# A change to a kernel

A Trainium2 kernel in raw Bass. Each change is traced through the code before it is run; then its result is given, and at the end why.

## The inputs

From the reference program:

~~~python
kernel_name = 'mk_lm_tower_d2_tok_ids4096_r4_b8214f'
~~~

The reference program's inputs, by name, type and shape:

~~~text
x: int32 [2, 1024]
L0_tok_dim_embedding: float32 [50257, 8]
L0_tok_compatibility: float32 [8, 8]
L0_attn_Wq: float32 [1024, 1024]
L0_attn_Wk: float32 [1024, 256]
L0_attn_Wv: float32 [1024, 256]
L0_attn_Wo: float32 [1024, 1024]
L0_ffn_W_base: float32 [1024, 1024]
L0_ffn_b_base: float32 [1024]
L0_ffn_W_router: float32 [8, 1024]
L0_ffn_A: float32 [8, 16, 1024]
L0_ffn_B: float32 [8, 1024, 16]
L1_attn_Wq: float32 [1024, 1024]
L1_attn_Wk: float32 [256, 1024]
L1_attn_Wv: float32 [256, 1024]
L1_attn_Wo: float32 [1024, 1024]
L1_ffn_A: float32 [8, 16, 1024]
L1_ffn_B: float32 [8, 1024, 16]
L1_ffn_Wr: float32 [8, 1024]
L1_ffn_br: float32 [8]
~~~

## The kernel

This version passes the check below. Parts that the changes do not touch are left out, as marked.

~~~python
from contextlib import ExitStack
from itertools import count
import concourse.bass as bass
from concourse import mybir
ALU = mybir.AluOpType
ACT = mybir.ActivationFunctionType
AX_X = mybir.AxisListType.X
F32 = mybir.dt.float32
BF16 = mybir.dt.bfloat16
I32 = mybir.dt.int32
U32 = mybir.dt.uint32
ds = bass.ds
P = 128
B = 2
T = 1024
D = 1024
NT = B * T // P
TT = T // P
# ... lines 19 to 31 left out
C = 8
NE = 8
R = 16
ER = NE * R
SCALE = float(DH) ** -0.5
EPS = 1e-5
# ... lines 38 to 48 stand in the diff
    return [(a, min(size, n - a)) for a in range(0, n, size)]
def over_tiles(eng, step, peeled=1):
    for j in range(peeled):
        step(j, j % 2, j == 0, False)
    with eng.Fori(0, (NT - 1 - peeled) // 2) as r:
# ... lines 54 to 56 left out
def inv_sqrt(nc, dve, x, x_half, tmp, y, steps=3):
    nc.vector.tensor_scalar(y.bitcast(I32), x.bitcast(I32), -0.5, float(0x5F3759DF), ALU.mult, ALU.add)
    dve.drain()
    for _ in range(steps):
# ... lines 61 to 79 left out
def token_map(nc, ids, embedding, compat, const, h_dram):
    with ExitStack() as ctx:
        sb = lambda n, s, d=F32: ctx.enter_context(nc.sbuf_tensor(n, s, d))
        ps = lambda n, s: ctx.enter_context(nc.psum_tensor(n, s, F32))
        sem = lambda n: ctx.enter_context(nc.semaphore(n))
        idx = sb("tok_idx", [P, NT], I32)
        rows = sb("tok_rows", [P, NT, C])
        prob = sb("tok_prob", [P, NT, C])
        top = sb("tok_top", [P, NT])
        total = sb("tok_total", [P, NT])
# ... lines 90 to 96 left out
        ids_in, const_in, rows_in = sem("t_ids_in"), sem("t_const_in"), sem("t_rows_in")
        shifted, exped, prob_ready = sem("t_shifted"), sem("t_exped"), sem("t_prob_ready")
        pT_done, pT_ready, pc_done, pc_ready = sem("t_pT_done"), sem("t_pT_ready"), sem("t_pc_done"), sem("t_pc_ready")
        map_done, h_ready, stored = sem("t_map_done"), sem("t_h_ready"), [sem(f"t_stored{k}") for k in range(4)]
        with nc.Block() as block:
            @block.gpsimd
            def _(pool):
                pool.dma_start(idx[:, :], ids).then_inc(ids_in, 16)
                pool.wait_ge(ids_in, 16)
                for j in range(NT):
                    nc.gpsimd.indirect_dma_start(
                        out=rows[:, j, :], out_offset=None, in_=embedding,
                        in_offset=bass.IndirectOffsetOnAxis(ap=idx[:, j:j + 1].bitcast(U32), axis=0),
                    ).then_inc(rows_in, 16)
            @block.sync
            def _(sp):
                sp.dma_start(ident[:, :], const["ident"]).then_inc(const_in, 16)
                sp.dma_start(cmat[:, :], compat).then_inc(const_in, 16)
                for j in range(NT):
                    sp.wait_ge(h_ready, j + 1)
                    sp.dma_start(h_dram[j * P:(j + 1) * P, :], hout[:, j % 4, :]).then_inc(stored[j % 4], 16)
                for k in range(4):
                    sp.wait_ge(stored[k], 16 * (NT // 4))
            @block.vector
            def _(dve):
                dve.wait_ge(rows_in, 16 * NT)
                nc.vector.tensor_reduce(top[:, :], rows[:, :, :], AX_X, ALU.max)
                dve.drain()
                nc.vector.tensor_tensor(prob[:, :, :], rows[:, :, :], top[:, :].unsqueeze(2).to_broadcast([P, NT, C]),
                                        ALU.subtract).then_inc(shifted, 1)
                dve.wait_ge(exped, 1)
                nc.vector.tensor_reduce(total[:, :], rows[:, :, :], AX_X, ALU.add)
                dve.drain()
                nc.vector.reciprocal(top[:, :], total[:, :])
                dve.drain()
                nc.vector.tensor_tensor(prob[:, :, :], rows[:, :, :], top[:, :].unsqueeze(2).to_broadcast([P, NT, C]),
                                        ALU.mult).then_inc(prob_ready, 1)
                for q in range(4):
                    dve.wait_ge(pT_done, q + 1)
                    nc.vector.tensor_copy(pT[:, q * BANK:(q + 1) * BANK],
                                          ps_t[0:C, q * BANK:(q + 1) * BANK]).then_inc(pT_ready, 1)
                for q in range(4):
                    dve.wait_ge(pc_done, q + 1)
                    nc.vector.tensor_copy(pcT[:, q * BANK:(q + 1) * BANK],
                                          ps_t[0:C, q * BANK:(q + 1) * BANK]).then_inc(pc_ready, 1)
            @block.tensor
            def _(pe):
                pe.wait_ge(const_in, 32)
                pe.wait_ge(prob_ready, 1)
                for j in range(NT):
                    m = nc.tensor.transpose(ps_t[0:C, j * P:(j + 1) * P], prob[:, j, :], ident[:, :])
                    if j % 4 == 3:
                        m.then_inc(pT_done, 1)
                for q in range(4):
                    pe.wait_ge(pT_ready, q + 1)
                    nc.tensor.matmul(ps_t[0:C, q * BANK:(q + 1) * BANK], cmat[:, :], pT[:, q * BANK:(q + 1) * BANK],
                                     start=True, stop=True).then_inc(pc_done, 1)
                pe.wait_ge(pc_ready, 4)
                for j in range(NT):
                    if j >= 2:
                        pe.wait_ge(h_ready, j - 1)
                    for a, n in chunks(T):
                        s0 = (j // TT) * T + a
                        m = nc.tensor.matmul(ps_h[:, j % 2, a:a + n], pcT[:, j * P:(j + 1) * P], pT[:, s0:s0 + n],
                                             start=True, stop=True)
                    m.then_inc(map_done, 1)
            @block.scalar
            def _(act):
                act.wait_ge(shifted, 1)
                nc.scalar.activation(rows[:, :, :], prob[:, :, :], ACT.Exp).then_inc(exped, 1)
                for j in range(NT):
                    act.wait_ge(map_done, j + 1)
                    if j >= 4:
                        act.wait_ge(stored[j % 4], 16 * (j // 4))
                    nc.scalar.activation(hout[:, j % 4, :], ps_h[:, j % 2, :], ACT.Tanh,
                                         scale=0.5).then_inc(h_ready, 1)
NUMBERS = count()
def wait_alone(eng, sem, value, met, met_value):
    if isinstance(value, int):
        eng.wait_ge(sem, value)
        return
    with eng.register(f"target_{next(NUMBERS)}") as target:
        eng.reg_mov(target, value)
        eng.wait_ge(met, met_value)
        eng.wait_ge(sem, target)
def project(nc, tag, w_in, use, w_dram, const, h_dram, qk_dram, v_dram):
    with ExitStack() as ctx:
        sb = lambda n, s, d=F32: ctx.enter_context(nc.sbuf_tensor(tag + n, s, d))
        ps = lambda n, s: ctx.enter_context(nc.psum_tensor(tag + n, s, F32))
        sem = lambda n: ctx.enter_context(nc.semaphore(tag + n))
# ... lines 187 to 202 left out
        const_in = sem("const_in")
# ... lines 204 to 213 left out
        with nc.Block() as block:
            @block.sync
            def _(sp):
                for j in range(2):
                    sp.dma_start(h[:, j, :], h_dram[j * P:(j + 1) * P, :]).then_inc(h_in[j], 16)
                sp.dma_start(ident[:, :], const["ident"]).then_inc(const_in, 16)
                sp.dma_start(rope[:, :, :], const["rope"].rearrange("p (a c) -> p a c", a=2)).then_inc(const_in, 16)
                for k in range(KD):
                    sp.dma_start(w[:, k, :], w_dram[k * P:(k + 1) * P, :]).then_inc(w_in[k], 16)
                def load(j, par):
                    wait_alone(sp, hn_ready, j + 1, const_in, 32)
                    h_at = j * P + 2 * P
                    sp.dma_start(h[:, par, :], h_dram[ds(h_at, P), :]).then_inc(h_in[par], 16)
                def store_v(j, par):
                    wait_alone(sp, v_ready, j + 1, const_in, 32)
# ... lines 229 to 231 left out
                def store_qk(j, par):
                    wait_alone(sp, qkT_ready, j * NQ + NQ, const_in, 32)
# ... lines 234 to 253 left out
            def _(pe):
# ... lines 255 to 293 left out
                pe.wait_ge(const_in, 32)
# ... lines 295 to 299 left out
            def _(act):
                def row_evac(j, par):
                    act.wait_ge(hT_done, j + 1)
                    if not (isinstance(j, int) and j < 2):
                        act.wait_ge(qkv_done, j * 3 - 3)
                    for a, n in chunks(D):
                        m = nc.scalar.copy(hT[:, par, a:a + n], ps_h[:, a:a + n])
                    m.then_inc(hT_ready, 1)
                def qk_evac(j, par):
                    for t, (a, n) in enumerate(TURNS):
                        act.wait_ge(qkT_done, j * NQ + (t + 1))
                        nc.scalar.copy(qkT[:, par, a:a + n], ps_qk[:, t % 3, 0:n]).then_inc(qkT_ready, 1)
                def step(j, par, first, last):
                    if not last:
                        row_evac(j + 1, 1 - par)
                    if not first:
                        if not (isinstance(j, int) and j < 3):
                            stored(j - 1, 1 - par, qk_out)
                        qk_evac(j - 1, 1 - par)
                def stored(j, par, sems):
                    act.wait_ge(sems[par], (j - par) * 8)
                row_evac(0, 0)
                step(0, 0, True, False)
                step(1, 1, False, False)
                step(2, 0, False, False)
                with act.Fori(0, (NT - 4) // 2) as r:
                    for c in (3, 4):
                        step(r * 2 + c, c % 2, False, False)
                step(NT - 1, (NT - 1) % 2, False, True)
                stored(NT - 1, (NT - 1) % 2, qk_out)
                qk_evac(NT - 1, (NT - 1) % 2)
            @block.gpsimd
            def _(pool):
                def step(j, par, first, last):
                    x = rot[:, par, :]
                    hi, mid, lo = (part[:, par, k * QK:(k + 1) * QK] for k in range(SPLITS))
                    if not (isinstance(j, int) and j < 2):
                        pool.wait_ge(qkT_done, j * NQ - NQ)
                    wait_alone(pool, rope_done, j * 3 + 3, const_in, 32)
                    nc.gpsimd.tensor_copy(hi, x)
                    pool.drain()
                    nc.gpsimd.tensor_tensor(x, x, hi, ALU.subtract)
                    pool.drain()
                    nc.gpsimd.tensor_copy(mid, x)
                    pool.drain()
                    nc.gpsimd.tensor_tensor(lo, x, mid, ALU.subtract).then_inc(parts_ready, 1)
                step(0, 0, True, False)
                step(1, 1, False, False)
                with pool.Fori(0, (NT - 4) // 2) as r:
                    for c in (2, 3):
                        step(r * 2 + c, c % 2, False, False)
                step(NT - 2, 0, False, False)
                step(NT - 1, 1, False, True)
            @block.vector
            def _(dve):
# ... lines 355 to 363 left out
                def rotate(j, par, n):
# ... lines 365 to 380 left out
                    nc.vector.tensor_tensor(rot[:, par, a:e], rot[:, par, a:e], half[:, n, 0:e - a],
                                            ALU.add).then_inc(rope_done, 1)
# ... lines 383 to 390 left out
                dve.wait_ge(const_in, 32)
# ... lines 392 to 400 left out
def load_queries_keys(sp, gi, q, k, qk_dram, arrived, wait=None):
# ... lines 402 to 405 left out
    for x in range(2):
        for r in range(4):
# ... lines 408 to 410 left out
            sp.dma_start(k[rows, x, :], qk_dram[ds(k_at + K_PARTS[x][r] * QK, DH), ds(t_at, T)]).then_inc(arrived, 16)
def load_values(sp, gi, v, v_dram, arrived, wait=None):
# ... lines 413 to 416 left out
    sp.dma_start(v, v_dram[:, ds(v_at, TT * DH)]).then_inc(arrived, 16)
def store_outputs(sp, gi, o, o_dram, done, wait):
# ... lines 419 to 421 left out
    sp.dma_start(o_dram.rearrange("(j p) c -> p j c", p=P)[:, ds(j_at, TT), ds(c_at, P)], o).then_inc(done, 16)
def store_turned(sp, gi, o, o_dram, done, wait):
# ... lines 424 to 426 left out
    sp.dma_start(o_dram[ds(c_at, P), ds(t_at, T)], o).then_inc(done, 16)
# ... lines 428 to 430 left out
def attention(nc, const, qk_dram, v_dram, o_dram):
# ... lines 432 to 436 left out
    SPU = 2 * G
    STEPS = UNITS * SPU
    WIDE = TT + 1
    SHARES = {i: [(0, i + 1)] if i < 4 else [(0, (i + 1) // 2), ((i + 1) // 2, i + 1 - (i + 1) // 2)] for i in range(TT)}
# ... lines 441 to 443 left out
    def plan():
        n, steps = 0, []
        for u in range(UNITS):
            for i in PAIRED[u % UPG]:
                for m in range(G):
                    mine = [(n + c, a, w) for c, (a, w) in enumerate(SHARES[i])]
# ... lines 450 to 452 left out
    PLAN = plan()
    with ExitStack() as ctx:
        sb = lambda n, s, d=F32: ctx.enter_context(nc.sbuf_tensor("a0_" + n, s, d))
        ps = lambda n, s: ctx.enter_context(nc.psum_tensor("a0_" + n, s, F32))
        sem = lambda n: ctx.enter_context(nc.semaphore("a0_" + n))
# ... lines 458 to 461 left out
        prob = sb("prob", [P, 2, T])
        probT = sb("probT", [P, 2, G, WIDE * P])
        shift = sb("shift", [P, 4])
        total, inv = sb("total", [P, 2, SPU]), sb("inv", [P, 2, SPU])
# ... lines 466 to 469 left out
        const_in, const_ready = sem("const_in"), sem("const_ready")
        group_in = [sem("group_in0"), sem("group_in1")]
        s_done, shift_ready, exp_done, t_done = sem("s_done"), sem("shift_ready"), sem("exp_done"), sem("t_done")
# ... lines 473 to 483 left out
        with nc.Block() as block:
            @block.sync
            def _(sp):
                sp.dma_start(ident[:, :], const["ident"]).then_inc(const_in, 16)
                sp.dma_start(bias_f[:, :], const["causal"]).then_inc(const_in, 16)
                for x in range(2):
                    load_queries_keys(sp, x, q[:, x, :, :, :], k[:, x, :, :], qk_dram, group_in[x])
                    load_values(sp, x, v[:, x, :], v_dram, group_in[x])
                def store(gi, x, it):
                    store_turned(sp, gi, o[:, x, :], o_dram, o_out[x],
                                 lambda: wait_alone(sp, o_ready, it * UNITS + (x + 1) * UPG, const_in, 32))
                with sp.Fori(0, LOOPS - 1) as it:
                    for x in range(2):
                        store(it * 2 + x, x, it)
                        load_queries_keys(sp, it * 2 + (2 + x), q[:, x, :, :, :], k[:, x, :, :], qk_dram, group_in[x],
                                          lambda: wait_alone(sp, o_out[x], it * 16 + 16, const_in, 32))
                        load_values(sp, it * 2 + (2 + x), v[:, x, :], v_dram, group_in[x])
                for x in range(2):
                    store(GROUPS - 2 + x, x, LOOPS - 1)
                for x in range(2):
                    sp.wait_ge(o_out[x], 16 * LOOPS)
            @block.tensor
            def _(pe):
                pe.wait_ge(const_ready, 1)
                def body(at, first, last):
                    def scores(s):
                        u, i, m, mine = PLAN[s % STEPS]
# ... lines 511 to 513 left out
                        wait_met(pe, exp_done, at(STEPS, s - 1))
# ... lines 515 to 526 left out
                    def turn(s):
                        u, i, m, mine = PLAN[s]
                        pe.wait_ge(exp_done, at(STEPS, s + 1))
# ... lines 530 to 567 left out
            def _(pool):
                def body(at, first, last):
                    for u in range(UNITS):
                        wait_alone(pool, inv_ready, at(UNITS, u + 1), const_in, 32)
                        nc.gpsimd.tensor_copy(inv_wide[:, u % 2, :].rearrange("p (s c) -> p s c", c=DH),
                                              inv[:, u % 2, :].unsqueeze(2).to_broadcast([P, SPU, DH])).then_inc(wide_ready, 1)
                over_pairs(pool, body)
            @block.scalar
            def _(act):
                def body(at, first, last):
                    def exps(s):
                        u, i, m, mine = PLAN[s % STEPS]
# ... lines 580 to 586 left out
                        nc.scalar.activation(prob[:, s % 2, 0:w], ps_s[:, s % 2, 0:w], ACT.Exp,
                                             bias=shift[:, s % 4:s % 4 + 1],
                                             accum_out=total[:, u % 2, j:j + 1]).then_inc(exp_done, 1)
                    def evac(s):
                        u, i, m, mine = PLAN[s]
# ... lines 592 to 613 left out
            def _(dve):
                dve.wait_ge(const_in, 32)
                nc.vector.tensor_copy(ident_b[:, :], ident[:, :])
                nc.vector.tensor_copy(bias_b[:, :], bias_f[:, :]).then_inc(const_ready, 1)
                def body(at, first, last):
                    def maxima(s):
                        u, i, m, mine = PLAN[s % STEPS]
# ... lines 621 to 624 left out
                    def evac(s):
                        u, i, m, mine = PLAN[s]
# ... lines 627 to 633 left out
                    def invert(u):
                        dve.wait_ge(exp_done, at(STEPS, (u + 1) * SPU))
                        nc.vector.reciprocal(inv[:, u % 2, :], total[:, u % 2, :]).then_inc(inv_ready, 1)
                    def normalise(u):
# ... lines 638 to 640 left out
                        nc.vector.tensor_tensor(
                            o[:, x, :].rearrange("p (i c) -> p i c", c=P)[:, low:high + 1:high - low, :],
                            ps_o[:, u % 2, 0:2 * P].rearrange("p (i c) -> p i c", c=P),
                            invT[:, u % 2, :].rearrange("p (i c) -> p i c", c=P), ALU.mult).then_inc(o_ready, 1)
# ... lines 645 to 654 left out
                    if last:
# ... lines 656 to 658 left out
def kept_attention(nc, const, qk_dram, v_dram, o_dram):
    PAIRS = B * H // 2
    PPG = G // 2
    TILES = [(m, i) for m in range(2) for i in range(TT)]
    RANKED = [(m, i) for m, i in TILES if i]
# ... lines 664 to 669 stand in the diff
        sem = lambda n: ctx.enter_context(nc.semaphore("a1_" + n))
        ident, bias_f = sb("ident", [P, P]), sb("bias_f", [P, P])
        ident_b, bias_b = sb("ident_b", [P, P], BF16), sb("bias_b", [P, P], BF16)
        table = sb("table", [P, 5, NS])
        iota = sb("iota", [P, 8])
        q, k, v = sb("q", [P, 2, G, T], BF16), sb("k", [P, 2, T], BF16), sb("v", [P, TT * DH])
        x = sb("x", [P, 2, 2 * SEG])
# ... lines 677 to 686 stand in the diff
        state = sb("state", [P, 2, 4, NS])
        bracket = sb("bracket", [P, 2, 2, 2, NS])
# ... lines 689 to 695 stand in the diff
        fail, failT = sb("fail", [P, 32]), sb("failT", [P, 32])
        fail2, fail2T, flag, any_flag = sb("fail2", [P, 32]), sb("fail2T", [P, 32]), sb("flag", [P, 32], I32), sb("any", [P, 1], I32)
        quadrants = sb("quadrants", [1, 4], I32)
        best, floor = sb("best", [P, 8]), sb("floor", [P, 1])
        ps_s, ps_t, ps_o = ps("ps_s", [P, 2, 2 * BANK]), ps("ps_t", [P, 3, BANK]), ps("ps_o", [P, 2 * TT, DH])
        const_in, const_ready = sem("const_in"), sem("const_ready")
        qk_in, v_in, o_out = sem("qk_in"), sem("v_in"), sem("o_out")
# ... lines 703 to 708 stand in the diff
        def stages(s):
            return dict(score=s + 1 < PAIRS, search=0 <= s < PAIRS, keep=0 <= s - 1 < PAIRS, value=0 <= s - 2 < PAIRS)
        ALL = dict(score=True, search=True, keep=True, value=True)
        FIRST_LOOP, LOOPS = 4, (PAIRS - 6) // 2
        def over_slots(eng, slot):
            for s in range(-1, FIRST_LOOP):
                slot(s, s % 2, stages(s))
            with eng.Fori(0, LOOPS) as r:
                for c in (0, 1):
                    slot(r * 2 + (FIRST_LOOP + c), c, ALL)
            for s in range(FIRST_LOOP + 2 * LOOPS, PAIRS + 2):
                slot(s, s % 2, stages(s))
        def share(seq, part, parts):
            return seq[len(seq) * part // parts:len(seq) * (part + 1) // parts]
        with nc.Block() as block:
            @block.sync
            def _(sp):
                sp.dma_start(ident[:, :], const["ident"]).then_inc(const_in, 16)
                sp.dma_start(bias_f[:, :], const["causal"]).then_inc(const_in, 16)
                sp.dma_start(table[:, :, :], const["search"].rearrange("p (a n) -> p a n", a=5)).then_inc(const_in, 16)
                sp.dma_start(iota[:, :], const["iota"][:, 0:8]).then_inc(const_in, 16)
                load_queries_keys(sp, 0, q[:, :, :, :], k[:, :, :], qk_dram, qk_in)
                load_values(sp, 0, v[:, :], v_dram, v_in)
                def load_next(g):
                    load_queries_keys(sp, g + 1, q[:, :, :, :], k[:, :, :], qk_dram, qk_in,
                                      lambda: wait_alone(sp, s_done, g * (4 * TT) + 4 * TT, const_in, 64))
                def group(g, ahead, more):
                    if ahead:
                        load_next(g + 1)
                    store_outputs(sp, g, o[:, :, :], o_dram, o_out,
                                  lambda: wait_alone(sp, o_ready, g * PPG + PPG, const_in, 64))
                    wait_alone(sp, o_out, g * 16 + 16, const_in, 64)
                    if more:
                        load_values(sp, g + 1, v[:, :], v_dram, v_in)
                load_next(0)
                with sp.Fori(0, B * HKV - 2) as g:
                    group(g, True, True)
                group(B * HKV - 2, False, True)
                group(B * HKV - 1, False, False)
            @block.tensor
            def _(pe):
                pe.wait_ge(const_ready, 1)
                def slot(s, par, st):
                    def scores(n):
# ... lines 753 to 755 left out
                        if not (isinstance(s, int) and s < 0 and n < 2):
                            pe.wait_ge(x_ready, (s + 1) * (2 * TT) + (n - 1))
# ... lines 758 to 765 left out
                    def turn(n, m, i, a, w):
                        if not (isinstance(s, int) and s == 2 and n < 3):
                            pe.wait_ge(probT_ready, (s - 2) * NC + (n - 2))
                        for c in range(0, w, P):
                            at = ps_seg(m, i) + a + c
                            mm = nc.tensor.transpose(ps_t[:, n % 3, c:c + P], prob[:, par, at:at + P], ident[:, :])
                        mm.then_inc(turn_done, 1)
                    def values(n):
                        m, i = TILES[n]
                        last = [c for c in CH if c[1:3] == (m, i)][-1][0]
                        pe.wait_ge(probT_ready, (s - 2) * NC + (last + 1))
                        for b in range(i + 1):
                            mm = nc.tensor.matmul(ps_o[:, n, :], probT[:, n % 2, b * P:(b + 1) * P],
                                                  v[:, b * DH:(b + 1) * DH], start=(b == 0), stop=(b == i))
                        mm.then_inc(pv_done, 1)
# ... lines 781 to 790 stand in the diff
                            if n:
                                values(n - 1)
                        values(2 * TT - 1)
                    if st["score"]:
                        for n in range(2 * TT):
                            scores(n)
                over_slots(pe, slot)
            @block.scalar
            def _(act):
                def slot(s, par, st):
                    def evac(n, m, i, a, w):
                        tile = TILES.index((m, i))
# ... lines 803 to 809 stand in the diff
                        if st["value"]:
                            for k, c in enumerate(CH):
                                if min(after[k], EVAC_PASSES * NS - 1) == step:
                                    evac(*c)
# ... lines 814 to 825 stand in the diff
                        ins.then_inc(signs_done, 1)
                        evacs(p * NS + NS - 1)
                    def exps(n, y):
                        m, i = TILES[n]
                        at, w = ps_seg(m, i), (i + 1) * P
                        if i:
                            ins = nc.scalar.activation(prob[:, y, at:at + w], x[:, y, at:at + w], ACT.Exp,
                                                       bias=shift[:, y, n:n + 1])
                        else:
# ... lines 835 to 841 stand in the diff
                        else:
                            for n in range(NS):
                                evacs(p * NS + n)
                        if st["search"] and p in EXPS:
                            if p == 2 and not (isinstance(s, int) and s < 2):
# ... lines 847 to 853 stand in the diff
                nc.vector.tensor_copy(ident_b[:, :], ident[:, :])
                nc.vector.tensor_copy(bias_b[:, :], bias_f[:, :]).then_inc(const_ready, 1)
                nc.vector.memset(fail[:, :], 0.0)
                nc.vector.memset(fail2[:, :], 0.0)
                nc.vector.memset(floor[:, :], MASKED)
                dve.drain()
                quantile, per_sign, aim, sign_low, sign_high = (table[:, k_, :] for k_ in range(5))
                for z in range(2):
                    for c in (1, 3):
                        nc.vector.tensor_copy(state[:, z, c, :], aim)
                def slot(s, par, st):
                    y = 1 - par
                    t, signs = state[:, par, 0, :], state[:, par, 2, :]
                    def start(z):
# ... lines 868 to 896 left out
                        nc.vector.tensor_tensor(t0, tmp[:, :], bracket[:, z, 1, 0, :], ALU.min).then_inc(t_ready, 1)
                    def narrow(p):
                        low, span_t, span_s = bracket[:, par, 0, :, :], span[:, 0, :], span[:, 1, :]
                        dve.wait_ge(signs_done, s * PASSES + (p + 1))
# ... lines 901 to 908 left out
                        if p == 0:
# ... lines 910 to 916 left out
                            nc.vector.tensor_tensor(new[:, :], new[:, :], low[:, 0, :], ALU.max)
                        else:
                            dve.drain()
                            nc.vector.tensor_tensor(span[:, :, :], low, bracket[:, par, 1, :, :], ALU.subtract)
                            nc.vector.tensor_tensor(new[:, :], low[:, 1, :], aim, ALU.subtract)
                            nc.vector.tensor_scalar(open_[:, :], miss2[:, :], 7.2 ** 2, None, ALU.is_gt)
                            dve.drain()
                            nc.vector.reciprocal(rs[:, :], span_s)
                            nc.vector.tensor_tensor(new[:, :], new[:, :], span_t, ALU.mult)
                            dve.drain()
                            nc.vector.tensor_tensor(new[:, :], new[:, :], rs[:, :], ALU.mult)
# ... lines 928 to 959 stand in the diff
                        dve.drain()
                        nc.vector.tensor_tensor(pick[:, :, :], hot[:, :, :], nine[:, :, 0:8], ALU.mult)
                        dve.drain()
                        nc.vector.tensor_reduce(limit[:, :], pick[:, :, :], AX_X, ALU.add)
                        nc.vector.tensor_tensor(hot[:, :, :], hot[:, :, :], nine[:, :, 1:9], ALU.mult)
                        dve.drain()
# ... lines 966 to 971 stand in the diff
                        nc.vector.transpose(failT[:, :], fail[:, :])
                        dve.drain()
                        nc.vector.tensor_reduce(fail2[:, 0:1], failT[:, :], AX_X, ALU.max)
                        dve.drain()
                        nc.vector.transpose(fail2T[:, :], fail2[:, :])
# ... lines 977 to 988 left out
                    def select_exactly(n):
                        m, i = RANKED[n]
                        at, w = ps_seg(m, i), (i + 1) * P
                        left, lost = below[:, 0, 0:w], below[:, 1, 0:w].bitcast(I32)
                        nc.vector.tensor_copy(left, x[:, y, at:at + w])
                        dve.drain()
                        with dve.Fori(0, KEEP // 8):
                            nc.vector.max(best[:, :], left)
                            dve.drain()
                            nc.vector.match_replace(out=left, in_to_replace=best[:, :], in_values=left,
# ... lines 999 to 1016 stand in the diff
                                                       accum_out=total[:, y, n:n + 1]).then_inc(prob_ready, 1)
                    def fetch(n):
# ... lines 1019 to 1024 stand in the diff
                        for first in tiles[::2]:
                            if st["keep"]:
                                for n in (first, first + 1):
                                    keep(n)
                                dve.drain()
                            if st["score"]:
                                for n in (first, first + 1):
                                    fetch(n)
                    def normalise():
                        dve.wait_ge(pv_done, (s - 2) * (2 * TT) + 2 * TT)
                        nc.vector.reciprocal(inv[:, :], total[:, par, :])
                        dve.drain()
                        for m in range(2):
                            c = (2 * par + m) * DH
                            ins = nc.vector.tensor_tensor(
                                o[:, :, c:c + DH], ps_o[:, m * TT:(m + 1) * TT, :],
                                inv[:, m * TT:(m + 1) * TT].unsqueeze(2).to_broadcast([P, TT, DH]), ALU.mult)
# ... lines 1042 to 1062 stand in the diff
                        if p == 4 and st["score"]:
# ... lines 1064 to 1070 stand in the diff
                over_slots(dve, slot)
def mixture(nc, tag, w_in, use, wo_dram, ar_dram, b_dram, base_dram, bias_dram, const, h_dram, o_dram, out_dram, turned):
    top2 = base_dram is not None
    AR = ER + NE
    with ExitStack() as ctx:
        sb = lambda n, s, d=F32: ctx.enter_context(nc.sbuf_tensor(tag + n, s, d))
        ps = lambda n, s: ctx.enter_context(nc.psum_tensor(tag + n, s, F32))
        sem = lambda n: ctx.enter_context(nc.semaphore(tag + n))
# ... lines 1079 to 1084 left out
        bias = sb("bias", [P, D if top2 else NE])
# ... lines 1086 to 1092 left out
        top, neg, total, inv = sb("top", [P, 1]), sb("neg", [P, 1]), sb("total", [P, 1]), sb("inv", [P, 1])
        weight = sb("weight", [P, NE])
        expd, best, at, at_f = sb("expd", [P, NE]), sb("best", [P, 8]), sb("at", [P, 8], U32), sb("at_f", [P, 2])
# ... lines 1096 to 1098 left out
        const_in, rest_in = sem("const_in"), sem("rest_in")
# ... lines 1100 to 1103 left out
        neg_ready, exp_done, low_ready = sem("neg_ready"), sem("exp_done"), sem("low_ready")
        lowT_done, lowT_ready, y_done, y_ready = sem("lowT_done"), sem("lowT_ready"), sem("y_done"), sem("y_ready")
        ab_loads = 4
        with nc.Block() as block:
            @block.sync
            def _(sp):
# ... lines 1110 to 1118 left out
                sp.dma_start(ident[:, :], const["ident"]).then_inc(const_in, 16)
# ... lines 1120 to 1122 left out
                sp.dma_start(bias[:, :], bias_dram.partition_broadcast(P)).then_inc(rest_in, 16)
# ... lines 1124 to 1127 left out
                def store(j, par, at):
                    wait_alone(sp, y_ready, j + 1, const_in, 16)
                    sp.dma_start(out_dram[ds(at, P), :],
                                 y[:, par, :]).then_inc(y_out[par], 16)
                def step(j, par):
                    next_at, at = j * P + 2 * P, j * P
                    if turned:
                        wait_alone(sp, wo_done, j * 2 + 2, const_in, 16)
                    else:
                        wait_alone(sp, oT_done, j + 1, const_in, 16)
# ... lines 1138 to 1148 left out
            def _(pe):
# ... lines 1150 to 1220 left out
                pe.wait_ge(const_in, 16)
# ... lines 1222 to 1230 left out
            def _(act):
# ... lines 1232 to 1247 left out
                def step(j, par, first, last):
# ... lines 1249 to 1253 left out
                    nc.scalar.activation(expd[:, :], logit[:, :], ACT.Exp, bias=neg[:, :],
                                         accum_out=total[:, :]).then_inc(exp_done, 1)
# ... lines 1256 to 1263 left out
            def _(dve):
# ... lines 1265 to 1277 left out
                def route(j, par):
# ... lines 1279 to 1286 left out
                    nc.vector.tensor_scalar(neg[:, :], top[:, :], -1.0, None, ALU.mult).then_inc(neg_ready, 1)
                    dve.wait_ge(exp_done, j + 1)
# ... lines 1289 to 1314 left out
                    nc.vector.tensor_tensor(low[:, :].rearrange("p (e r) -> p e r", r=R),
                                            ps_a[:, 0:ER].rearrange("p (e r) -> p e r", r=R),
                                            mix[:, :].unsqueeze(2).to_broadcast([P, NE, R]),
                                            ALU.mult).then_inc(low_ready, 1)
                def finish(j, par):
# ... lines 1320 to 1325 left out
                    nc.vector.tensor_tensor(y[:, par, :], ps_y[:, :], h[:, par, :], ALU.add).then_inc(y_ready, 1)
# ... lines 1327 to 1336 left out
def constants():
# ... lines 1338 to 1351 left out
    for _ in range(40):
# ... lines 1353 to 1357 left out
    search = np.stack([z, -0.5 / slope, columns - 2 * AIM, columns - 2 * keys, columns], axis=1)
    search = search.reshape(P, 5 * NS).astype(np.float32)
# ... lines 1360 to 1409 left out
~~~

## The check

Each version is built for the chip and then run in the instruction-level simulator with its race detector on. The run must end, and the outputs must be finite and agree with the reference within bounds. A version can fail by a data race, a semaphore race, a deadlock, NaN or inf, wrong values, a read of memory that it has not written, or a refusal by the build. The simulator fills memory that was never written with NaN and refuses most reads of bytes that still belong to an earlier tile. The race detector takes semaphore waits and drains, with what follows from them, as order. Queue order serves between TensorE's matmuls and transposes, except in the row-tile case below; on another engine it does not order a compute instruction's write after an earlier compute instruction's read, whatever the distance. It also counts as data races, when nothing orders them, two engines on one PSUM bank and 32-partition quadrant, reads included; two matmuls from different row tiles of one tiling mode into one bank and quadrant; and two Pool instructions in which different Q7 cores both read or both write the same 16 partitions, the cores being counted from each operand's start partition. A wait on an engine's compute instruction covers its earlier compute instructions. Most reads of SBUF or PSUM bytes last written under another tensor's name are refused, padding included.

## Change 1, to the kernel above

~~~diff
--- before.py
+++ after.py
@@ -38,11 +38,15 @@
 LORA = 2.0
 KEEP = 128
 AIM = KEEP - 3.5
-MASKED = -1e30
+MASKED = -1e18
 TAKEN = -3e38
 SEG = TT * (TT + 1) // 2 * P
 NS = 2 * (TT - 1)
 PASSES = 5
+WIDE = 2.0 ** 116
+STEEP = 2.0 ** 64
+ALL_KEPT = -1e17
+FP8 = mybir.dt.float8e4
 def off(i):
     return P * i * (i + 1) // 2
 def chunks(n, size=BANK):
@@ -664,6 +668,9 @@
     CH = [(n, m, i, a, w) for n, (m, i, a, w) in enumerate(
         (m, i, a, w) for m, i in TILES for a, w in chunks((i + 1) * P))]
     NC = len(CH)
+    EARLY = [n for n, (m, i) in enumerate(TILES) if m == 0 or i == 0]
+    LATE = [n for n, (m, i) in enumerate(TILES) if m == 1 and i]
+    NE0, NL = len(EARLY), len(LATE)
     with ExitStack() as ctx:
         sb = lambda n, s, d=F32: ctx.enter_context(nc.sbuf_tensor("a1_" + n, s, d))
         ps = lambda n, s: ctx.enter_context(nc.psum_tensor("a1_" + n, s, F32))
@@ -677,10 +684,10 @@
         prob = sb("prob", [P, 2, 2 * SEG])
         probT = sb("probT", [P, 2, T])
         o = sb("o", [P, TT, G * DH])
-        sign = sb("sign", [P, SEG], BF16)
-        above = sb("above", [P, 2, T], BF16)
+        sign, last = sb("sign", [P, SEG], FP8), sb("last", [P, 2 * SEG], FP8)
         below = sb("below", [P, 2, T])
         top, shift = sb("top", [P, 2, 2 * TT]), sb("shift", [P, 2, 2 * TT])
+        late_shift = sb("late_shift", [P, NL])
         total, inv = sb("total", [P, 2, 2 * TT]), sb("inv", [P, 2 * TT])
         stats, mv = sb("stats", [P, NS, 6]), sb("mv", [P, NS, 2])
         var, var_h, tmp, rs, dev = (sb(n, [P, NS]) for n in ("var", "var_h", "tmp", "rs", "dev"))
@@ -689,7 +696,7 @@
         side = sb("side", [P, 2, NS], I32)
         span, new, open_ = sb("span", [P, 2, NS]), sb("new", [P, NS]), sb("open", [P, NS], I32)
         miss, miss2 = sb("miss", [P, NS]), sb("miss2", [P, NS])
-        exact = sb("exact", [P, NS])
+        over, off_aim, steep = sb("over", [P, NS]), sb("off_aim", [P, NS]), sb("steep", [P, NS])
         rank, nine = sb("rank", [P, NS]), sb("nine", [P, NS, 9])
         hot, pick = sb("hot", [P, NS, 8]), sb("pick", [P, NS, 8])
         limit, follow = sb("limit", [P, NS]), sb("follow", [P, NS])
@@ -703,6 +710,7 @@
         s_done, x_ready = sem("s_done"), sem("x_ready")
         t_ready, signs_done = sem("t_ready"), sem("signs_done")
         exp_done, prob_ready = sem("exp_done"), sem("prob_ready")
+        limit_ready, masked, late_done = sem("limit_ready"), sem("masked"), sem("late_done")
         turn_done, probT_ready, pv_done, o_ready = sem("turn_done"), sem("probT_ready"), sem("pv_done"), sem("o_ready")
         def ps_seg(m, i):
             return m * SEG + off(i)
@@ -781,10 +789,12 @@
                     if st["value"]:
                         if par == 0:
                             pe.wait_ge(v_in, (s - 2) * 8 + 16)
-                        pe.wait_ge(prob_ready, (s - 2) * NS + NS)
+                        pe.wait_ge(prob_ready, (s - 2) * (TT - 1) + (TT - 1))
                         if not (isinstance(s, int) and s == 2):
                             pe.wait_ge(o_ready, s - 2)
                         for n in range(2 * TT):
+                            if n == LATE[0]:
+                                pe.wait_ge(late_done, (s - 2) * NL + NL)
                             for c in CH:
                                 if c[1:3] == TILES[n]:
                                     turn(*c)
@@ -803,7 +813,8 @@
                         act.wait_ge(turn_done, (s - 2) * NC + (n + 1))
                         nc.scalar.copy(probT[:, tile % 2, a:a + w], ps_t[:, n % 3, 0:w]).then_inc(probT_ready, 1)
                     EVAC_PASSES = 2
-                    counted = [sum(2 + i for _, i in (RANKED * EVAC_PASSES)[:k]) for k in range(EVAC_PASSES * NS + 1)]
+                    counted = [sum(2 + i for _, i in (RANKED * EVAC_PASSES)[:k]) + 20 * (k // NS)
+                               for k in range(EVAC_PASSES * NS + 1)]
                     moved = [sum(c[4] for c in CH[:k]) for k in range(NC)]
                     after = [sum(f * moved[-1] < g * counted[-1] for f in counted[1:]) for g in moved]
                     def evacs(step):
@@ -814,12 +825,13 @@
                     def count(p):
                         if p == 0:
                             act.drain()
-                        act.wait_ge(t_ready, s * PASSES + (p + 1))
+                        wait_alone(act, t_ready, s * PASSES + (p + 1), const_in, 64)
                         for n, (m, i) in enumerate(RANKED):
                             at, w = ps_seg(m, i), (i + 1) * P
                             if n == TT - 1:
                                 act.drain()
-                            ins = nc.scalar.activation(sign[:, off(i):off(i) + w], x[:, par, at:at + w], ACT.Sign, scale=-1.0,
+                            to = last[:, at:at + w] if p == PASSES - 1 else sign[:, off(i):off(i) + w]
+                            ins = nc.scalar.activation(to, x[:, par, at:at + w], ACT.Sign, scale=-1.0, saturate=False,
                                                        bias=state[:, par, 0, n:n + 1], accum_out=state[:, par, 2, n:n + 1])
                             if n < NS - 1:
                                 evacs(p * NS + n)
@@ -835,7 +847,15 @@
                             ins = nc.scalar.activation(prob[:, y, at:at + w], x[:, y, at:at + w], ACT.Exp,
                                                        bias=shift[:, y, n:n + 1], accum_out=total[:, y, n:n + 1])
                         ins.then_inc(exp_done, 1)
-                    EXPS = {2: range(0, TT + 3), 3: range(TT + 3, 2 * TT)}
+                    def late_exps():
+                        for k, n in enumerate(LATE):
+                            m, i = TILES[n]
+                            at, w = ps_seg(m, i), (i + 1) * P
+                            act.wait_ge(masked, (s - 1) * NL + (k + 1))
+                            nc.scalar.activation(prob[:, 1 - par, at:at + w], prob[:, 1 - par, at:at + w], ACT.Exp,
+                                                 bias=late_shift[:, k:k + 1],
+                                                 accum_out=total[:, 1 - par, n:n + 1]).then_inc(late_done, 1)
+                    EXPS = {2: EARLY[:6], 3: EARLY[6:]}
                     for p in range(PASSES):
                         if st["search"]:
                             count(p)
@@ -847,7 +867,28 @@
                                 act.wait_ge(o_ready, s - 1)
                             for n in EXPS[p]:
                                 exps(n, par)
+                    if st["keep"]:
+                        late_exps()
                 over_slots(act, slot)
+            @block.gpsimd
+            def _(pool):
+                def slot(s, par, st):
+                    y = 1 - par
+                    def mask(n):
+                        m, i = TILES[n]
+                        r = RANKED.index((m, i))
+                        at, w = ps_seg(m, i), (i + 1) * P
+                        gap = prob[:, y, at:at + w]
+                        nc.gpsimd.tensor_scalar(gap, x[:, y, at:at + w], STEEP, steep[:, r:r + 1], ALU.mult, ALU.add)
+                        pool.drain()
+                        nc.gpsimd.tensor_scalar(gap, gap, 0.0, TAKEN, ALU.min, ALU.max)
+                        pool.drain()
+                        nc.gpsimd.tensor_tensor(gap, gap, x[:, y, at:at + w], ALU.add).then_inc(masked, 1)
+                    if st["keep"]:
+                        wait_alone(pool, limit_ready, s, const_in, 64)
+                        for n in LATE:
+                            mask(n)
+                over_slots(pool, slot)
             @block.vector
             def _(dve):
                 dve.wait_ge(const_in, 64)
@@ -928,32 +969,31 @@
                             dve.drain()
                             nc.vector.tensor_tensor(new[:, :], low[:, 0, :], new[:, :], ALU.subtract)
                         dve.drain()
-                        ins = nc.vector.copy_predicated(t, open_[:, :], new[:, :])
-                        if p < PASSES - 1:
-                            ins.then_inc(t_ready, 1)
+                        nc.vector.copy_predicated(t, open_[:, :], new[:, :]).then_inc(t_ready, 1)
                     def rank_steps(n, r):
                         m, i = RANKED[n]
                         at, w = ps_seg(m, i), (i + 1) * P
-                        tl = state[:, y, 0, n:n + 1]
                         return (
-                            lambda: nc.vector.tensor_scalar(above[:, r, 0:w], x[:, y, at:at + w], tl, None, ALU.is_ge,
-                                                            ALU.add, accum_out=exact[:, n:n + 1]),
-                            lambda: nc.vector.scalar_tensor_tensor(out=below[:, r, 0:w], in0=above[:, r, 0:w],
-                                                                   scalar=MASKED, in1=x[:, y, at:at + w], op0=ALU.mult,
-                                                                   op1=ALU.add),
+                            lambda: nc.vector.scalar_tensor_tensor(out=below[:, r, 0:w], in0=last[:, at:at + w],
+                                                                   scalar=WIDE, in1=x[:, y, at:at + w], op0=ALU.mult,
+                                                                   op1=ALU.min, accum_out=over[:, n:n + 1]),
                             lambda: nc.vector.max(nine[:, n, 1:9], below[:, r, 0:w]),
                         )
                     def rank_some(mine):
                         todo = [rank_steps(n, k % 2) for k, n in enumerate(mine)]
-                        for c in range(len(mine) + 2 if todo else 0):
-                            for d in (2, 1, 0):
+                        for c in range(len(mine) + 1 if todo else 0):
+                            for d in (1, 0):
                                 if 0 <= c - d < len(mine):
                                     todo[c - d][d]()
                             dve.drain()
                     def choose():
                         tl = state[:, y, 0, :]
-                        nc.vector.tensor_scalar(rank[:, :], exact[:, :], -1.0, float(KEEP), ALU.mult, ALU.add)
+                        nc.vector.tensor_tensor(off_aim[:, :], state[:, y, 2, :], aim, ALU.subtract)
                         nc.vector.tensor_copy(nine[:, :, 0], tl)
+                        dve.drain()
+                        nc.vector.tensor_scalar(rank[:, :], off_aim[:, :], 0.5, KEEP - AIM, ALU.mult, ALU.add)
+                        nc.vector.scalar_tensor_tensor(out=off_aim[:, :], in0=over[:, :], scalar=2.0 / WIDE,
+                                                       in1=off_aim[:, :], op0=ALU.mult, op1=ALU.subtract)
                         dve.drain()
                         nc.vector.tensor_tensor(hot[:, :, :], iota[:, :].unsqueeze(1).to_broadcast([P, NS, 8]),
                                                 rank[:, :].unsqueeze(2).to_broadcast([P, NS, 8]), ALU.is_equal)
@@ -966,6 +1006,9 @@
                         nc.vector.tensor_reduce(follow[:, :], hot[:, :, :], AX_X, ALU.add)
                         dve.drain()
                         nc.vector.tensor_tensor(fail[:, 0:NS], follow[:, :], limit[:, :], ALU.is_lt)
+                        dve.drain()
+                        nc.vector.scalar_tensor_tensor(out=fail[:, 0:NS], in0=off_aim[:, :], scalar=0.5 - 2 * AIM,
+                                                       in1=fail[:, 0:NS], op0=ALU.is_lt, op1=ALU.mult)
                         dve.drain()
                         nc.vector.tensor_scalar(fail[:, 0:NS], fail[:, 0:NS], -1.0, 1.0, ALU.mult, ALU.add)
                         dve.drain()
@@ -999,18 +1042,18 @@
                                                     imm_value=TAKEN)
                             dve.drain()
                         nc.vector.tensor_scalar(lost, left, TAKEN / 2, None, ALU.is_gt)
-                        nc.vector.memset(limit[:, n:n + 1], MASKED / 2)
+                        nc.vector.memset(limit[:, n:n + 1], ALL_KEPT)
                         dve.drain()
                         nc.vector.copy_predicated(x[:, y, at:at + w], lost, floor[:, :].to_broadcast([P, w]))
                         dve.drain()
                     def keep(n):
                         m, i = TILES[n]
-                        if i == 0:
+                        if n not in EARLY or i == 0:
                             return
                         r = RANKED.index((m, i))
                         at, w = ps_seg(m, i), (i + 1) * P
                         if n == 1:
-                            dve.wait_ge(exp_done, (s - 1) * (2 * TT) + 2 * TT)
+                            dve.wait_ge(exp_done, (s - 1) * NE0 + NE0)
                         nc.vector.scalar_tensor_tensor(out=prob[:, y, at:at + w], in0=x[:, y, at:at + w],
                                                        scalar=limit[:, r:r + 1], in1=prob[:, y, at:at + w],
                                                        op0=ALU.is_ge, op1=ALU.mult,
@@ -1019,6 +1062,8 @@
                         m, i = TILES[n]
                         at, w = ps_seg(m, i), (i + 1) * P
                         dve.wait_ge(s_done, (s + 1) * (2 * TT) + (n + 1))
+                        if n in LATE and st["keep"]:
+                            dve.wait_ge(masked, (s - 1) * NL + (LATE.index(n) + 1))
                         nc.vector.tensor_scalar(x[:, y, at:at + w], ps_s[:, n % 2, 0:w], 1.0, None, ALU.mult, ALU.max,
                                                 accum_out=top[:, y, n:n + 1]).then_inc(x_ready, 1)
                     def keep_and_fetch(tiles):
@@ -1042,21 +1087,28 @@
                         ins.then_inc(o_ready, 1)
                     def exact_where_needed():
                         with dve.If_ne(raised(any_flag), 0):
-                            wait_alone(dve, exp_done, (s - 1) * (2 * TT) + 2 * TT, const_in, 64)
+                            wait_alone(dve, exp_done, (s - 1) * NE0 + NE0, const_in, 64)
                             for n in range(NS):
                                 with dve.If_ne(raised(flag[:, n:n + 1]), 0):
                                     select_exactly(n)
                                 dve.nop()
                         dve.nop()
                         dve.drain()
-                    RANKS = [[*range(0, TT - 2), TT - 1], [TT - 2, *range(TT + 1, NS)], [TT], (), ()]
-                    KEEPS = [(), (), range(0, 4), range(4, 14), range(14, 2 * TT)]
+                    RANKS = [range(0, TT - 1), range(TT - 1, NS), (), (), ()]
+                    KEEPS = [(), (), range(0, 2), range(2, 10), range(10, 2 * TT)]
                     def part(p):
                         if st["keep"]:
+                            if p == 0:
+                                wait_alone(dve, signs_done, s * PASSES, const_in, 64)
                             rank_some(RANKS[p])
                             if p == 2:
                                 choose()
                                 exact_where_needed()
+                                if not (isinstance(s, int) and s == 1):
+                                    dve.wait_ge(late_done, (s - 1) * NL)
+                                nc.vector.tensor_copy(late_shift[:, :], shift[:, y, LATE[0]:LATE[-1] + 1])
+                                nc.vector.tensor_scalar(steep[:, :], limit[:, :], -STEEP, None,
+                                                        ALU.mult).then_inc(limit_ready, 1)
                         if p == 2 and st["value"]:
                             normalise()
                         keep_and_fetch(KEEPS[p])
@@ -1064,7 +1116,7 @@
                             start(y)
                     for p in range(PASSES):
                         part(p)
-                        if st["search"]:
+                        if st["search"] and p < PASSES - 1:
                             narrow(p)
                             dve.drain()
                 any_raised = dve.alloc_register("any_raised")
~~~

### Trace

1. The diff, in order.
   - Constants: MASKED becomes -1e18. WIDE (2^116), STEEP (2^64), ALL_KEPT and FP8 are new.
   - EARLY and LATE lists, NE0, NL.
   - Buffers: `sign` to FP8, `last` new, `above` gone, `late_shift` new, `exact` replaced by `over`, `off_aim`, `steep`.
   - Semaphores `limit_ready`, `masked`, `late_done`.
   - PE: new `prob_ready` count, wait on `late_done`.
   - ACT: `counted` weights, pass 4 writes `last`, `late_exps`, EXPS.
   - Pool: new block with `mask`.
   - DVE: every narrow increments `t_ready`, rank from `last`, `choose` rewritten, fail term, `keep` and `fetch` waits, RANKS/KEEPS, `late_shift` and `steep`, narrow only for p < 4.

2. Lists and counts. TT = 8, so NS = 14. TILES 0..7 have m = 0, and 8 is (1,0). EARLY is 0..8 (NE0 = 9) and LATE is 9..15 (NL = 7). ACT runs EARLY[:6] and EARLY[6:], giving 9 `exp_done` per slot, and DVE waits `(s - 1) * NE0 + NE0`: at s = 1 that is 9. `keep` increments `prob_ready` for tiles 1..7, which is 7 per slot, and PE waits `(s - 2) * 7 + 7`. These agree.

3. `t_ready`: formerly start plus narrow 0..3 made 5 per slot. Now narrow runs only for p = 0..3 and always increments, so 5 again. `signs_done` stays 5 per slot, and `wait_alone(dve, signs_done, s * PASSES, ...)` at s = 1 asks 5, met by pass 4 of slot 0. That closes the read of `last` and `state[:, y, 2, :]`, which ACT writes.

4. Can ACT overwrite `last` in slot s while DVE ranks from it? Pass 4 waits `t_ready` s*5+5, raised by narrow(3), after the ranks of parts 0 and 1 and their drains. Closed. The `below` ring: at trip c the max reads buffer (c-1)%2 and the new write goes to c%2, then a drain. With 7 tiles c runs 0..7, so the last max is issued. Closed.

5. Space. PSUM of 8 banks fits DH = 32 (4 + 3 + 1 banks). The per-partition bytes: x and prob 147456, q 16384, k 4096, v 1024, probT 8192, o 4096, sign 4608, last 9216, below 8192, the four ident/bias tiles 1536, small tiles about 5292. The total is about 210092 against about 208 KiB, and 32-byte rounding of some 40 small tiles stays near 211200. It fits; the change itself adds about 650 bytes.

6. Pool `mask`: does it race on prob or x? It waits `limit_ready` s, raised in DVE slot s part 2. The prior readers of prob[:, y] LATE are transposes of pair s-3, finished before normalise in slot s-1, which DVE ran earlier. x[:, y] was written by DVE long before, and `select_exactly` also precedes the increment. Between its three instructions stand drains. Pool touches SBUF only, all from partition 0. DVE `fetch` of LATE waits `masked` before overwriting x. Closed.

7. `steep` and `late_shift` are rewritten each slot. `dve.wait_ge(late_done, (s - 1) * NL)` at s = 2 asks 7, the whole of slot 1, and ACT waited on `masked` before each. So Pool's reads of `steep` and ACT's of `late_shift` are finished, also in slots PAIRS-1 and PAIRS where no fetch runs. `limit` is settled by the drain closing `exact_where_needed`. Closed.

8. Deadlock? ACT at the end of slot s waits `masked`, Pool waits DVE part 2, and DVE part 2 waits `late_done` of slot s-1 and ACT passes 0 and 1 of slot s, all issued before. PE's `late_done` wait in slot s needs slot s-1's late exps, which precede ACT's evacuations of slot s. No cycle.

9. Values. x = -1e18 times 2^64 is -1.8e37, finite, and ALL_KEPT gives 1.8e36 in `steep`. For x at or above the limit the gap clamps to 0 and x returns; below it is hugely negative and Exp gives 0. With a strictly above, `signs - aim` is 2*AIM - 2a - ties, so rank = 128 - a without ties, and `over * 2 / WIDE` is -2a. The difference is -249 without ties, below -248.5; one tie gives -248 and raises the fail flag. The algebra holds, and a failed tile goes to the exact path. A limit of -WIDE would need fewer than 8 elements under t, which 256 columns or more exclude when the rank lies in 0..7.

10. The `choose` neighbours, one by one. First `tensor_tensor(off_aim, state..., aim, subtract)` and the copy into `nine[:, :, 0]`, then `dve.drain()`. Next `nc.vector.tensor_scalar(rank[:, :], off_aim[:, :], 0.5, ...)` reads `off_aim`. The very next instruction is `scalar_tensor_tensor(out=off_aim[:, :], in0=over[:, :], ..., in1=off_aim[:, :], ...)`, which writes all 14 columns of `off_aim`. Is there a drain or wait between? The printed lines have none; the `dve.drain()` stands after both.

11. Does DVE queue order close that? The check says that outside TensorE queue order does not order a write after an earlier read, whatever the distance. The Trainium skill's VectorE page describes the pipeline flush between vector operations as a start gap and not a data-visibility fence, so it supplies no such order either. The in-place read by the second instruction is its own; the read by the first, of another output, is the unprotected one. It occurs in every keep slot, from s = 1 on.

12. The later `fail` rewrite has a drain before and after: `is_lt` into `fail`, drain, in-place `mult`, drain. In part 2, `late_shift` and `steep` write different tiles. No second pair of this kind appears in the printed lines.

13. Weighing: waits, counts, space and arithmetic close. The `off_aim` read by `rank` followed directly by the overwrite of `off_aim` is unordered on every schedule and is met at the first `choose` in slot 1, before any output. The forecast is a data race there. The remaining doubt is builder acceptance of FP8 with `saturate=False`, which the Trainium skill does not settle.

Verdict before the run: it fails with a data race (chance of passing: 8 in 100).

### Result

The version passed the check.

## Why change 1 passed

A near version produced NaN or inf:

~~~text
NonfiniteError: a1_prob has 8128 nonfinite elements, 24.8046875%
~~~

From that version to this one:

~~~diff
--- before.py
+++ after.py
@@ -39,5 +39,5 @@
 KEEP = 128
 AIM = KEEP - 3.5
-MASKED = -1e30
+MASKED = -1e18
 TAKEN = -3e38
 SEG = TT * (TT + 1) // 2 * P
@@ -46,5 +46,5 @@
 WIDE = 2.0 ** 116
 STEEP = 2.0 ** 64
-ALL_KEPT = -1e18
+ALL_KEPT = -1e17
 FP8 = mybir.dt.float8e4
 def off(i):
@@ -688,4 +688,5 @@
         below = sb("below", [P, 2, T])
         top, shift = sb("top", [P, 2, 2 * TT]), sb("shift", [P, 2, 2 * TT])
+        late_shift = sb("late_shift", [P, NL])
         total, inv = sb("total", [P, 2, 2 * TT]), sb("inv", [P, 2 * TT])
         stats, mv = sb("stats", [P, NS, 6]), sb("mv", [P, NS, 2])
@@ -825,5 +826,5 @@
                         if p == 0:
                             act.drain()
-                        act.wait_ge(t_ready, s * PASSES + (p + 1))
+                        wait_alone(act, t_ready, s * PASSES + (p + 1), const_in, 64)
                         for n, (m, i) in enumerate(RANKED):
                             at, w = ps_seg(m, i), (i + 1) * P
@@ -853,5 +854,5 @@
                             act.wait_ge(masked, (s - 1) * NL + (k + 1))
                             nc.scalar.activation(prob[:, 1 - par, at:at + w], prob[:, 1 - par, at:at + w], ACT.Exp,
-                                                 bias=shift[:, 1 - par, n:n + 1],
+                                                 bias=late_shift[:, k:k + 1],
                                                  accum_out=total[:, 1 - par, n:n + 1]).then_inc(late_done, 1)
                     EXPS = {2: EARLY[:6], 3: EARLY[6:]}
@@ -1099,9 +1100,12 @@
                         if st["keep"]:
                             if p == 0:
-                                dve.wait_ge(signs_done, s * PASSES)
+                                wait_alone(dve, signs_done, s * PASSES, const_in, 64)
                             rank_some(RANKS[p])
                             if p == 2:
                                 choose()
                                 exact_where_needed()
+                                if not (isinstance(s, int) and s == 1):
+                                    dve.wait_ge(late_done, (s - 1) * NL)
+                                nc.vector.tensor_copy(late_shift[:, :], shift[:, y, LATE[0]:LATE[-1] + 1])
                                 nc.vector.tensor_scalar(steep[:, :], limit[:, :], -STEEP, None,
                                                         ALU.mult).then_inc(limit_ready, 1)
~~~

The riskiest place is the first Pool instruction of `mask`, which forms `x * STEEP + steep` and writes it into `prob`. `MASKED = -1e18` keeps it finite: -1e18 times 2^64 is about -1.8e37, inside the float32 range. The clamp with `TAKEN` comes one instruction later, so it cannot protect that first write.

The near version had `MASKED = -1e30`. The product, about -1.8e49, overflows to -inf in `prob`. Its message counts 8128 elements, which is 128 · 127 / 2, the strict upper triangle of one diagonal block. 24.8046875% of 32768 is 8128, and 32768 is 128 × 256. That is the width of tile (1,1), the first entry of `LATE`. The causal table's lines are left out, but the count fits its masked entries taking `MASKED`.

`ALL_KEPT = -1e17` belongs with it. `select_exactly` sets lost elements to `MASKED` through `floor`, and `keep` tests `x >= limit`. With both at -1e18, early lost elements, whose `prob` was already computed, would stay (not run). The deciding rule is float32 overflow, from the code; the nonfinite check comes from the message.

The trace in hindsight. Step 10 is true: no drain or wait stands between the two instructions. Step 11 went wrong, and step 13 built on it. It treated `rank` reading `off_aim` and the next `scalar_tensor_tensor` overwriting it as a data race that the check would report. The pair is in the passing version and runs from slot 1, yet the run was clean. The printed checker sentence, read literally, would flag it; what exempts this pair is not shown, so that conflict stays open.

Step 11 also leaned on the skill's warning that the flush is not a data-visibility fence. The measurements there are of reads after writes, not a write after a read. The PSUM page calls VectorE's queue strict FIFO, though the vector page says an unheld operation can start earlier; neither settles the chip.

Step 9 did the deciding sum, -1.8e37 and finite, but did not note that -1e30 would have overflowed before the clamp. Its recount of -249 without ties against -248.5 holds.

To carry over. When a mask is built by scaling before clamping, multiply the most negative stored value by the scale and check the first written intermediate against the float32 range. Then check that the keep-all limit still lies above the masked floor.
